# A change to a kernel

A Trainium2 kernel in raw Bass. Each change is traced through the code before it is run; then its result is given, and at the end why.

## The inputs

From the reference program:

~~~python
kernel_name = 'mk_gnn_resnorm_d4_gnn_r32_b39a66'
~~~

The reference program's inputs, by name, type and shape:

~~~text
x: float32 [3125, 256]
src: int32 [53125]
dst: int32 [53125]
edge_attr_8: float32 [53125, 8]
edge_weight: float32 [53125]
L0_gnn_W: float32 [4, 64, 256]
L0_gnn_attn: float32 [4, 128]
L1_gnn_W_in: float32 [256, 256]
L1_gnn_b_in: float32 [256]
L1_gnn_W1: float32 [3, 256, 256]
L1_gnn_b1: float32 [3, 256]
L1_gnn_g1: float32 [3, 256]
L1_gnn_be1: float32 [3, 256]
L1_gnn_W2: float32 [3, 256, 256]
L1_gnn_b2: float32 [3, 256]
L1_gnn_g_out: float32 [3, 256]
L1_gnn_b_out: float32 [3, 256]
L2_gnn_W: float32 [256, 256]
L2_gnn_b: float32 [256]
L3_gnn_W: float32 [256, 256]
L3_gnn_b: float32 [256]
~~~

## The kernel

This version passes the check below. Parts that the changes do not touch are left out, as marked.

~~~python
import concourse.bass as bass
from concourse import mybir
from contextlib import ExitStack, contextmanager
F32 = mybir.dt.float32
I32 = mybir.dt.int32
U32 = mybir.dt.uint32
ALU = mybir.AluOpType
ACT = mybir.ActivationFunctionType
AX = mybir.AxisListType
P = 128
N = 3125
E = 53125
D = 256
H, OUT = 4, 64
# ... lines 15 to 17 left out
NPAD = NT * P
LAST = N - (NT - 1) * P
EC = -(-E // P)
EFULL = E // EC
ETAIL = E - EFULL * EC
# ... lines 23 to 32 stand in the diff
REC = 4
HW = OUT + 1
ZW = H * HW
ZR = ZW + H
AW = ZW + 1
NEG = -1.0e30
SLOPE = 0.01
# ... lines 40 to 42 left out
DEN_EPS = 1e-9
NCOL = 512
CHUNKS = [(c, min(NCOL, NPAD - c)) for c in range(0, NPAD, NCOL)]
# ... lines 46 to 51 stand in the diff
        self.engine, self.sem, self.n = engine, sem, 0
    def __call__(self, instruction):
        instruction.then_inc(self.sem, 1)
        self.n += 1
    def wait(self):
        self.engine.wait_ge(self.sem, self.n)
    def step(self, instruction):
        self(instruction)
        self.wait()
def build(nc, A):
    stages = []
    @contextmanager
    def stage(*names):
        stages.append(names)
        sems = [nc.alloc_semaphore(f"{n}_{len(stages)}") for n in names]
        with nc.Block() as block:
            yield sems, block
        nc.clear_and_free_semaphores(sems)
        nc.all_engine_barrier()
# ... lines 71 to 77 stand in the diff
        def rows(t):
            return t.rearrange("(t p) f -> p t f", p=P)
        ident = sb("ident", [P, P])
        iota = sb("iota", [P, P])
        x = sb("x", [P, NT, D])
        acc = sb("acc", [P, NT + 1, AW])
        list_dst = sb("edges_by_dst", [P, BLOCKS, REC])
        list_src = sb("edges_by_src", [P, BLOCKS, REC])
        tile_dst = sb("tile_of_group_dst", [P, GROUPS], I32)
        tile_src = sb("tile_of_group_src", [P, GROUPS], I32)
        dst_score = sb("dst_score", [P, NT + 1, H])
        dinv = sb("dinv", [P, NT])
        stats = sb("node_stats", [P, NT, 6])
        meanvar = sb("node_meanvar", [P, NT, 2])
        rstd = sb("node_rstd", [P, NT])
# ... lines 93 to 98 stand in the diff
            weight = sb("weight", [P, EC], F32, pre)
            tile_f = sb("tile_f", [P, EC], F32, pre)
            part = sb("part", [P, EC], I32, pre)
# ... lines 102 to 107 left out
            groups_f = sb("groups_f", [P, NT], F32, pre)
            group_end = sb("group_end", [P, NT], F32, pre)
            offset = sb("offset", [P, NT + 1], F32, pre)
# ... lines 111 to 119 stand in the diff
            pos_stage = sb("pos_stage", [P, 2, SU], U32, pre)
            attr = sb("attr", [125, EA], F32, pre)
            attr_sum = sb("attr_sum", [P, 1], F32, pre)
# ... lines 123 to 125 left out
            ) as ((s_cleared, s_edges, s_const, s_pool, s_chain, s_counted, s_summed, s_read,
                   s_filled, s_x, s_attr, s_attr_sum, s_attr_all), block):
                sums = [ps.enter_context(nc.psum_tensor(f"sums{i}", [P, 2, 32], F32)) for i in range(2)]
                attr_all = ps.enter_context(nc.psum_tensor("attr_all", [P, 1], F32))
                @block.sync
                def _(sp):
                    sp.wait_ge(s_cleared, 1)
                    for name, to in (("dst", key_dst), ("src", key_src), ("edge_weight", weight)):
                        sp.dma_start(to[0:EFULL, :], A[name][0:EFULL * EC].rearrange("(p c) -> p c", c=EC)).then_inc(s_edges, 16)
# ... lines 135 to 159 left out
                def _(dve):
# ... lines 161 to 180 left out
                    def place(n, key, other, rec, pos, tile_of_group):
# ... lines 182 to 195 left out
                        ahead, total = sums[n][:, 0, 0:NT + 1], sums[n][:, 1, 0:NT]
# ... lines 197 to 208 left out
                        for t in range(NT + 1):
# ... lines 210 to 213 left out
                            if t < NT:
                                last(nc.vector.scalar_tensor_tensor(tile_g[:, :], group_id[:, :], group_end[:, t:t + 1],
                                                                    tile_g[:, :], ALU.is_ge, ALU.add))
# ... lines 217 to 223 stand in the diff
                    dve.wait_ge(s_attr_all, 1)
                    last.step(nc.vector.tensor_scalar(zero_mean[:, :], attr_all[:, :], 1.0 / (8 * E), 0.0, ALU.mult, ALU.mult))
                @block.tensor
                def _(pe):
                    pe.wait_ge(s_const, 2)
                    for n in range(2):
                        pe.wait_ge(s_counted, n + 1)
                        nc.tensor.matmul(sums[n][:, 0, 0:NT + 1], before[:, :], count[:, :], start=True, stop=True)
                        nc.tensor.matmul(sums[n][:, 1, 0:NT + 1], every[:, :], count[:, :],
# ... lines 233 to 239 stand in the diff
                    def _(dve):
                        def copy(col, h):
                            nc.vector.tensor_scalar(rec_stage[:, h, :, :], rec[:, bass.ds(col, SU), :], 1.0, None, ALU.mult).then_inc(s_staged, 1)
                            nc.vector.tensor_scalar(pos_stage[:, h, :], pos[:, bass.ds(col, SU)], 1.0, None, ALU.mult).then_inc(s_staged, 1)
                        for h in range(2):
                            copy(h * SU, h)
                        with dve.Fori(1, SITER) as it:
                            for h in range(2):
                                dve.wait_ge(s_scat[h], it * (16 * SU))
                                copy(it * (2 * SU) + h * SU, h)
                    @block.gpsimd
                    def _(pool):
                        with pool.Fori(0, SITER) as it:
                            for h in range(2):
                                pool.wait_ge(s_staged, it * 4 + 2 * h + 2)
                                pool.sem_inc(s_seen, 1)
                                for j in range(SU):
                                    pool.indirect_dma_start(to, bass.IndirectOffsetOnAxis(ap=pos_stage[:, h, j:j + 1], axis=0),
                                                            rec_stage[:, h, j, :], None).then_inc(s_scat[h], 16)
                        for h in range(2):
                            pool.wait_ge(s_scat[h], SITER * 16 * SU)
# ... lines 261 to 269 stand in the diff
        def layer_norm(dve, last, act_sem, sqrt_sem):
            for t in range(NT):
                last(nc.vector.bn_stats(stats[:, t, :], x[:, t, :]))
            last.wait()
            for t in range(NT):
                last(nc.vector.bn_aggr(meanvar[:, t, :], stats[:, t, :]))
            last.wait()
            dve.sem_inc(act_sem, 1)
# ... lines 278 to 282 left out
            last.wait()
# ... lines 284 to 297 left out
                def _(act):
                    for n, (k, t0, nt) in enumerate(units):
                        act.wait_ge(s_turned, n + 1)
                        nc.scalar.activation(xT[:, k, t0 * P:(t0 + nt) * P], turned[n % 4][:, 0:nt * P],
                                             ACT.Copy).then_inc(s_copied, 1)
        def project(tag, loads, width, finish, table, table_width):
            with ExitStack() as ps, stage("s_w", "s_prod", "s_fin", "s_stored") as ((s_w, s_prod, s_fin, s_stored), block):
# ... lines 305 to 326 left out
                def _(dve):
                    if loads:
                        dve.wait_ge(s_w, 16 * len(loads))
                    for t in range(NT):
# ... lines 331 to 396 stand in the diff
        def h0_rows(t, prod):
            if t is None:
# ... lines 399 to 423 left out
        with stage("s_out") as ((s_out,), block):
            @block.sync
            def _(sp):
# ... lines 427 to 439 stand in the diff
        def _(dve):
            nc.vector.memset(acc[:, :, :], 0.0).then_inc(s_clear, 1)
            dve.wait_ge(s_clear, 1)
def residual_norm(nc, stage, v, tag, acc, how):
    x, brow, dinv, rstd, meanvar, eps, big = (v[n] for n in ("x", "brow", "dinv", "rstd", "meanvar", "eps", "big"))
    A = v["A"]
    with stage("s_chain", "s_bias", "s_var", "s_std", "s_pre", "s_tanh") as ((s_chain, s_bias, s_var, s_std, s_pre, s_tanh), block):
        bias = {"unit": "L2_gnn_b", "tanh": "L3_gnn_b", None: None}[how]
        @block.sync
        def _(sp):
            if bias:
                sp.dma_start(brow[:, :], A[bias].rearrange("(a n) -> a n", a=1).broadcast_to([P, D])).then_inc(s_bias, 16)
                sp.wait_ge(s_bias, 16)
# ... lines 453 to 502 left out
def layer_mlp(nc, A, stage, v):
    l, xT, hT, acc, column, ident, sb, rows, node_d = (
# ... lines 505 to 519 left out
                def _(sp):
                    for k in range(KC):
                        sp.dma_start(w[m][:, k, 0:D], weights[m][l, k * P:(k + 1) * P, :]).then_inc(s_w, 16)
                    for i in range(3):
                        for k in range(KC):
                            sp.dma_start(column[:, 3 * m + i, k:k + 1],
                                         A[vectors[3 * m + i]][l, k * P:(k + 1) * P].rearrange("(p a) -> p a", a=1)).then_inc(s_vec, 16)
# ... lines 527 to 581 left out
            def _(act):
                for n, (t0, nt) in enumerate(units):
                    act.wait_ge(s_turned, n + 1)
                    nc.scalar.activation(acc[:, t0:t0 + nt, 0:D], turned[n % 4][:, 0:nt, :], ACT.Copy).then_inc(s_copied, 1)
            @block.sync
            def _(sp):
                if l < LAYERS - 1:
                    for t0 in range(0, NT, 5):
                        sp.wait_ge(s_copied, (t0 + 5 + 1) // 2)
                        sp.dma_start(rows(node_d)[:, t0:t0 + 5, :], acc[:, t0:t0 + 5, 0:D]).then_inc(s_stored, 16)
                    sp.wait_ge(s_stored, 16 * (NT // 5))
def attention(nc, A, stage, v):
    sb, rows, z_d, x, xT, big, acc, ident, iota, w_sb, w2_sb, gathered, select, slot_node, dst_score = (
        v[n] for n in ("sb", "rows", "z_d", "x", "xT", "big", "acc", "ident", "iota", "w_sb", "w2_sb", "gathered",
                       "select", "slot_node", "dst_score"))
    edges, tile_of_group, dinv = v["list_dst"], v["tile_dst"], v["dinv"]
    with ExitStack() as own:
        a_diag = sb("a_diag", [P, KC, 2 * H], F32, own)
        with ExitStack() as ps, stage("s_zero", "s_load", "s_prod", "s_x") as ((s_zero, s_load, s_prod, s_x), block):
# ... lines 601 to 603 left out
            def _(sp):
# ... lines 605 to 610 left out
                for h in range(H):
                    at = (h * OUT) % P
# ... lines 613 to 618 left out
            def _(dve):
                nc.vector.memset(a_diag[:, :, :], 0.0).then_inc(s_zero, 1)
                nc.vector.memset(xT[:, :, N:NPAD], 0.0).then_inc(s_zero, 1)
                nc.vector.memset(acc[:, :, :], 0.0)
                dve.wait_ge(s_prod, 1)
                nc.vector.tensor_copy(heads[:, :, :, OUT], score_w[:, :, 0:H])
                nc.vector.tensor_copy(w_sb[:, :, ZW:ZR], score_w[:, :, H:2 * H]).then_inc(s_x, 1)
                dve.wait_ge(s_x, 1)
            @block.tensor
            def _(pe):
                pe.wait_ge(s_load, 16 * (3 * KC + 2 * H))
                for m in range(KC):
                    for k in range(KC):
                        last = nc.tensor.matmul(score_w[:, m, :], w2_sb[:, k, m * P:(m + 1) * P], a_diag[:, k, :],
                                                start=k == 0, stop=k == KC - 1)
                last.then_inc(s_prod, 1)
# ... lines 635 to 637 left out
            return nc.vector.tensor_copy(big[:, t, 0:ZR], prod[:, 0:ZR])
        v["project"]("z", [], ZR, z_rows, z_d, ZW)
# ... lines 640 to 651 stand in the diff
            @block.vector
            def _(dve):
                nc.vector.memset(top[:, :, :], NEG)
                nc.vector.memset(peak[:, :, :], NEG * SLOPE)
# ... lines 656 to 794 stand in the diff
            def _(act):
                act.wait_ge(s_deg, 1)
                nc.scalar.activation(dinv[:, :], dinv[:, :], ACT.Sqrt).then_inc(s_root, 1)
                act.wait_ge(s_var, 1)
                nc.scalar.activation(v["rstd"][:, :], v["meanvar"][:, :, 1], ACT.Sqrt, bias=v["eps"][:, 0:1]).then_inc(s_std, 1)
            @block.vector
            def _(dve):
                last = Chain(dve, s_chain)
                last.step(nc.vector.tensor_scalar(dinv[:, :], acc[:, 0:NT, ZW], 1.0, None, ALU.add))
                dve.sem_inc(s_deg, 1)
                sums = acc[:, 0:NT, 0:ZW].rearrange("p t (q o) -> p t q o", q=H)
# ... lines 806 to 838 left out
~~~

## The check

Each version is built for the chip and then run in the instruction-level simulator with its race detector on. The run must end, and the outputs must be finite and agree with the reference within bounds. A version can fail by a data race, a semaphore race, a deadlock, NaN or inf, wrong values, a read of memory that it has not written, or a refusal by the build. The simulator fills memory that was never written with NaN and refuses most reads of bytes that still belong to an earlier tile.

## Change 1, to the kernel above

~~~diff
--- before.py
+++ after.py
@@ -23,10 +23,13 @@
 GROUP = 256
 BPG = GROUP // P
 GROUPS = (E + NT * (GROUP - 1)) // GROUP
-GPC = 4
+GPC = 2
 BPC = GPC * BPG
-ITER = GROUPS // (2 * GPC)
-assert GROUPS == ITER * 2 * GPC
+RING = 4
+GPI = RING * GPC
+BPI = GPI * BPG
+ITER = GROUPS // GPI
+assert GROUPS == ITER * GPI
 BLOCKS = GROUPS * BPG
 SLOTS = GROUPS * GROUP
 TRASH = NT
@@ -46,6 +49,10 @@
 SU = 8
 SITER = EC // (2 * SU)
 assert SITER * 2 * SU == EC
+SG = 4
+SB = SG * RING
+SPAIRS = EC // (2 * SB)
+assert SPAIRS * 2 * SB == EC and 2 * SPAIRS < ITER
 EA = E * 8 // 125
 class Chain:
     def __init__(self, engine, sem):
@@ -71,7 +78,8 @@
     dram = {n: nc.dram_tensor(n, s, F32).ap() for n, s in (
         ("list_by_dst", [SLOTS + EC, REC]), ("list_by_src", [SLOTS + EC, REC]),
         ("z_table", [NPAD, ZW]), ("node_table", [NPAD, D]))}
-    list_dst_d, list_src_d, z_d, node_d = (dram[n] for n in ("list_by_dst", "list_by_src", "z_table", "node_table"))
+    list_dst_d, list_src_d, z_d, node_d = (
+        dram[n] for n in ("list_by_dst", "list_by_src", "z_table", "node_table"))
     with ExitStack() as outer:
         def sb(name, shape, dt=F32, where=outer):
             return where.enter_context(nc.sbuf_tensor(name, shape, dt))
@@ -93,6 +101,8 @@
         zero_mean = sb("zero_times_mean", [P, 1])
         eps = sb("eps", [P, 1])
         brow = sb("bias_row", [P, D])
+        rec_src = sb("rec_src", [P, EC, REC])
+        pos_src = sb("pos_src", [P, EC], U32)
         with ExitStack() as pre:
             key_dst = sb("key_dst", [P, EC], I32, pre)
             key_src = sb("key_src", [P, EC], I32, pre)
@@ -111,9 +121,8 @@
             group_id = sb("group_id", [P, GROUPS], F32, pre)
             tile_g = sb("tile_g", [P, GROUPS], F32, pre)
             rec_dst = sb("rec_dst", [P, EC, REC], F32, pre)
-            rec_src = sb("rec_src", [P, EC, REC], F32, pre)
             pos_dst = sb("pos_dst", [P, EC], F32, pre)
-            pos_src = sb("pos_src", [P, EC], F32, pre)
+            pos_src_f = sb("pos_src_f", [P, EC], F32, pre)
             before = sb("before", [P, P], F32, pre)
             every = sb("every", [P, P], F32, pre)
             rec_stage = sb("rec_stage", [P, 2, SU, REC], F32, pre)
@@ -217,7 +226,8 @@
                         last.wait()
                         last(nc.vector.tensor_copy(tile_of_group[:, :], tile_g[:, :]))
                     place(0, key_dst, key_src, rec_dst, pos_dst, tile_dst)
-                    place(1, key_src, key_dst, rec_src, pos_src, tile_src)
+                    place(1, key_src, key_dst, rec_src, pos_src_f, tile_src)
+                    last.step(nc.vector.tensor_copy(pos_src[:, :], pos_src_f[:, :]))
                     dve.wait_ge(s_attr, 16)
                     last.step(nc.vector.reduce_sum(attr_sum[0:125, :], attr[:, :], AX.X))
                     dve.sem_inc(s_attr_sum, 1)
@@ -233,7 +243,7 @@
                                          start=True, stop=True).then_inc(s_summed, 1)
                     pe.wait_ge(s_attr_sum, 1)
                     nc.tensor.matmul(attr_all[:, :], every[:, :], attr_sum[:, :], start=True, stop=True).then_inc(s_attr_all, 1)
-            for rec, pos, to in ((rec_dst, pos_dst, list_dst_d), (rec_src, pos_src, list_src_d)):
+            for rec, pos, to in ((rec_dst, pos_dst, list_dst_d),):
                 with stage("s_staged", "s_scat0", "s_scat1", "s_seen") as ((s_staged, s_scat0, s_scat1, s_seen), block):
                     s_scat = (s_scat0, s_scat1)
                     @block.vector
@@ -261,9 +271,9 @@
         big = sb("big", [P, NT + 1, ZR])
         xT = sb("xT", [P, KC, NPAD])
         hT = big[:, :, :].rearrange("p t f -> p (t f)")[:, 0:KC * NPAD].rearrange("p (k n) -> p k n", k=KC)
-        gathered = sb("gathered", [P, 2, BPC, AW])
-        select = sb("select", [P, 2, BPC, P])
-        slot_node = sb("slot_node", [P, 2, BPC], U32)
+        gathered = sb("gathered", [P, RING, BPC, AW])
+        select = sb("select", [P, RING, BPC, P])
+        slot_node = sb("slot_node", [P, RING, BPC], U32)
         w_sb = sb("w_sb", [P, KC, ZR])
         w2_sb = sb("w2_sb", [P, KC, D])
         column = sb("column", [P, 8, KC])
@@ -331,66 +341,71 @@
                         dve.wait_ge(s_prod, t + 1)
                         finish(t, prod[t % 4]).then_inc(s_fin, 1)
         def aggregate(tag, edges, tile_of_group, weighted):
-            with ExitStack() as ps, stage("s_index", "s_seen", "s_gath0", "s_gath1", "s_select", "s_sum", "s_added") as (
-                    (s_index, s_seen, s_gath0, s_gath1, s_select, s_sum, s_added), block):
-                s_gath = (s_gath0, s_gath1)
-                total = [ps.enter_context(nc.psum_tensor(f"total{i}_{tag}", [P, 512], F32)) for i in range(GPC)]
+            with ExitStack() as ps, stage("s_index", "s_seen", "s_gath0", "s_gath1", "s_gath2", "s_gath3", "s_select",
+                                          "s_sum", "s_added") as (
+                    (s_index, s_seen, *s_gath, s_select, s_sum, s_added), block):
+                total = [ps.enter_context(nc.psum_tensor(f"total{i}_{tag}", [P, 512], F32)) for i in range(GPI)]
                 @block.scalar
                 def _(act):
                     with act.Fori(0, ITER) as it:
-                        for h in range(2):
-                            act.wait_ge(s_sum, it * (2 * GPC) + (h + 1) * GPC)
-                            nc.scalar.activation(slot_node[:, h, :], edges[:, bass.ds(it * (2 * BPC) + h * BPC, BPC), 0],
+                        for r in range(RING):
+                            act.wait_ge(s_sum, it * GPI + (r + 1) * GPC)
+                            nc.scalar.activation(slot_node[:, r, :], edges[:, bass.ds(it * BPI + r * BPC, BPC), 0],
                                                  ACT.Copy).then_inc(s_index, 1)
                 @block.gpsimd
                 def _(pool):
                     with pool.Fori(0, ITER) as it:
-                        for h in range(2):
-                            pool.wait_ge(s_index, it * 2 + h + 1)
+                        for r in range(RING):
+                            pool.wait_ge(s_index, it * RING + (r + 1))
                             pool.sem_inc(s_seen, 1)
                             for j in range(BPC):
-                                pool.indirect_dma_start(gathered[:, h, j, 0:D], None, node_d,
-                                                        bass.IndirectOffsetOnAxis(ap=slot_node[:, h, j:j + 1], axis=0)
-                                                        ).then_inc(s_gath[h], 16)
+                                pool.indirect_dma_start(gathered[:, r, j, 0:D], None, node_d,
+                                                        bass.IndirectOffsetOnAxis(ap=slot_node[:, r, j:j + 1], axis=0)
+                                                        ).then_inc(s_gath[r], 16)
                 @block.tensor
                 def _(pe):
-                    pe.sem_inc(s_sum, 2 * GPC)
+                    pe.sem_inc(s_sum, GPI)
                     with pe.Fori(0, ITER) as it:
-                        for h in range(2):
-                            pe.wait_ge(s_gath[h], it * (16 * BPC) + 16 * BPC)
-                            pe.wait_ge(s_select, it * (2 * BPC) + (h + 1) * BPC)
-                            for g in range(GPC):
-                                pe.wait_ge(s_added, it * (2 * GPC) + h * GPC + g + 1)
+                        for r in range(RING):
+                            pe.wait_ge(s_gath[r], it * (16 * BPC) + 16 * BPC)
+                            pe.wait_ge(s_select, it * BPI + (r + 1) * BPC)
+                            for g in range(r * GPC, (r + 1) * GPC):
+                                pe.wait_ge(s_added, it * GPI + (g + 1))
                                 for b in range(BPG):
-                                    j = g * BPG + b
-                                    last = nc.tensor.matmul(total[g][:, 0:D], select[:, h, j, :], gathered[:, h, j, 0:D],
+                                    j = (g - r * GPC) * BPG + b
+                                    last = nc.tensor.matmul(total[g][:, 0:D], select[:, r, j, :], gathered[:, r, j, 0:D],
                                                             start=b == 0, stop=b == BPG - 1)
                                 last.then_inc(s_sum, 1)
                 @block.vector
                 def _(dve):
-                    dve.sem_inc(s_added, GPC)
+                    def one_hots(it, r):
+                        dve.wait_ge(s_sum, it * GPI + (r + 1) * GPC)
+                        for j in range(BPC):
+                            at = edges[:, bass.ds(it * BPI + (r * BPC + j), 1), :]
+                            if weighted:
+                                one = nc.vector.tensor_scalar(select[:, r, j, :], iota[:, :], at[:, 0, 1:2], at[:, 0, 2:3],
+                                                              ALU.is_equal, ALU.mult)
+                            else:
+                                one = nc.vector.tensor_scalar(select[:, r, j, :], iota[:, :], at[:, 0, 1:2], None, ALU.is_equal)
+                            one.then_inc(s_select, 1)
+                    def add(it, r):
+                        for g in range(r * GPC, (r + 1) * GPC):
+                            group = it * GPI + g
+                            t = dve.value_load(tile_of_group[0:1, bass.ds(group, 1)], min_val=0, max_val=TRASH)
+                            dve.wait_ge(s_sum, group + (GPI + 1))
+                            dve.wait_ge(s_added, group + GPI)
+                            nc.vector.tensor_tensor(acc[:, bass.ds(t, 1), 0:D], total[g][:, 0:D],
+                                                    acc[:, bass.ds(t, 1), 0:D], ALU.add).then_inc(s_added, 1)
+                    dve.sem_inc(s_added, GPI)
                     with dve.Fori(0, ITER) as it:
-                        for h in range(2):
-                            dve.wait_ge(s_sum, it * (2 * GPC) + (h + 1) * GPC)
-                            for j in range(BPC):
-                                block_ = it * (2 * BPC) + (h * BPC + j)
-                                if weighted:
-                                    one = nc.vector.tensor_scalar(select[:, h, j, :], iota[:, :],
-                                                                  edges[:, bass.ds(block_, 1), 1],
-                                                                  edges[:, bass.ds(block_, 1), 2], ALU.is_equal, ALU.mult)
-                                else:
-                                    one = nc.vector.tensor_scalar(select[:, h, j, :], iota[:, :],
-                                                                  edges[:, bass.ds(block_, 1), 1], None, ALU.is_equal)
-                                one.then_inc(s_select, 1)
-                            for g in range(GPC):
-                                group = it * (2 * GPC) + (h * GPC + g)
-                                t = dve.value_load(tile_of_group[0:1, bass.ds(group, 1)], min_val=0, max_val=TRASH)
-                                dve.wait_ge(s_sum, group + (2 * GPC + 1))
-                                dve.wait_ge(s_added, group + GPC)
-                                nc.vector.tensor_tensor(acc[:, bass.ds(t, 1), 0:D], total[g][:, 0:D],
-                                                        acc[:, bass.ds(t, 1), 0:D], ALU.add).then_inc(s_added, 1)
-        reload_lists(nc, stage, list_dst, list_src, list_dst_d, list_src_d)
+                        for r in range(RING):
+                            one_hots(it, r)
+                            if r:
+                                add(it, r - 1)
+                        add(it, RING - 1)
+        reload_list(nc, stage, list_dst, list_dst_d)
         attention(nc, A, stage, locals())
+        reload_list(nc, stage, list_src, list_src_d)
         to_feature_major(x, "h0")
         bias_load = lambda name: (brow[:, :], A[name].rearrange("(a n) -> a n", a=1).broadcast_to([P, D]))
         load_w = lambda to, w: [(to[:, k, 0:D], w[k * P:(k + 1) * P, :]) for k in range(KC)]
@@ -427,13 +442,12 @@
                 sp.dma_start(A["out"][0:(NT - 1) * P, :].rearrange("(t p) f -> p t f", p=P), x[:, 0:NT - 1, :]).then_inc(s_out, 16)
                 sp.dma_start(A["out"][(NT - 1) * P:N, :], x[0:LAST, NT - 1, :]).then_inc(s_out, 16)
                 sp.wait_ge(s_out, 32)
-def reload_lists(nc, stage, list_dst, list_src, list_dst_d, list_src_d):
-    with stage("s_lists") as ((s_lists,), block):
+def reload_list(nc, stage, to, of):
+    with stage("s_list") as ((s_list,), block):
         @block.sync
         def _(sp):
-            for to, of in ((list_dst, list_dst_d), (list_src, list_src_d)):
-                sp.dma_start(to[:, :, :], of[0:SLOTS, :].rearrange("(b p) w -> p b w", p=P)).then_inc(s_lists, 16)
-            sp.wait_ge(s_lists, 32)
+            sp.dma_start(to[:, :, :], of[0:SLOTS, :].rearrange("(b p) w -> p b w", p=P)).then_inc(s_list, 16)
+            sp.wait_ge(s_list, 16)
 def clear(nc, stage, acc):
     with stage("s_clear") as ((s_clear,), block):
         @block.vector
@@ -640,12 +654,15 @@
         top = sb("top", [P, NT + 1, H], F32, own)
         peak = sb("peak", [P, NT + 1, H], F32, own)
         masked = sb("masked", [P, H, GROUP], F32, own)
-        miss = sb("miss", [P, GROUP], F32, own)
+        miss = sb("miss", [P, 2, GROUP], F32, own)
+        rec_stage = sb("rec_stage_src", [P, 2, SB, REC], F32, own)
+        pos_stage = sb("pos_stage_src", [P, 2, SB], U32, own)
+        rec_src, pos_src = v["rec_src"], v["pos_src"]
         select_t = sb("select_t", [P, GROUP], F32, own)
         block_top = sb("block_top", [P, H], F32, own)
         node_side = sb("node_side", [P, 2 * H], F32, own)
         raised = sb("raised", [P, H], F32, own)
-        keep = sb("keep", [P, H], F32, own)
+        keep = sb("keep", [P, 2, H], F32, own)
         logit = sb("logit", [P, BPG, H], F32, own)
         logit2 = sb("logit2", [P, BPG, H], F32, own)
         with stage("s_init") as ((s_init,), block):
@@ -656,139 +673,235 @@
                 nc.vector.memset(gathered[:, :, :, ZW:AW], 1.0)
                 nc.vector.tensor_copy(dst_score[:, 0:NT, :], big[:, 0:NT, ZW:ZR]).then_inc(s_init, 1)
                 dve.wait_ge(s_init, 1)
-        names = ("s_index", "s_seen", "s_gath0", "s_gath1", "s_hot", "s_miss", "s_masked", "s_turned", "s_top", "s_chain",
-                 "s_nodes", "s_keep", "s_seln", "s_side", "s_logit", "s_exp", "s_row", "s_sum", "s_added")
+        names = ("s_index", "s_seen", "s_gath0", "s_gath1", "s_gath2", "s_gath3", "s_hot", "s_miss", "s_masked", "s_hot_t",
+                 "s_masked_t", "s_chain", "s_nodes", "s_keep", "s_select_t", "s_side", "s_logit", "s_exp", "s_row",
+                 "s_sum", "s_scaled", "s_added", "s_stage0", "s_stage1", "s_scat0", "s_scat1")
         with ExitStack() as ps, stage(*names) as (
-                (s_index, s_seen, s_gath0, s_gath1, s_hot, s_miss, s_masked, s_turned, s_top, s_chain,
-                 s_nodes, s_keep, s_seln, s_side, s_logit, s_exp, s_row, s_sum, s_added), block):
-            s_gath = (s_gath0, s_gath1)
+                (s_index, s_seen, s_gath0, s_gath1, s_gath2, s_gath3, s_hot, s_miss, s_masked, s_hot_t,
+                 s_masked_t, s_chain, s_nodes, s_keep, s_select_t, s_side, s_logit, s_exp, s_row,
+                 s_sum, s_scaled, s_added, s_stage0, s_stage1, s_scat0, s_scat1), block):
+            s_gath, s_stage, s_scat = (s_gath0, s_gath1, s_gath2, s_gath3), (s_stage0, s_stage1), (s_scat0, s_scat1)
             masked_t = ps.enter_context(nc.psum_tensor("masked_t", [P, H, GROUP], F32))
-            hot_t = ps.enter_context(nc.psum_tensor("hot_t", [P, GROUP], F32))
+            hot_t = ps.enter_context(nc.psum_tensor("hot_t", [P, 512], F32))
             side = ps.enter_context(nc.psum_tensor("side", [P, BPG, 2 * H], F32))
-            total = ps.enter_context(nc.psum_tensor("total", [P, 512], F32))
+            total = [ps.enter_context(nc.psum_tensor(f"total{i}", [P, 512], F32)) for i in range(2)]
+            def wait(engine, sem, value):
+                if not isinstance(value, int) or value > 0:
+                    engine.wait_ge(sem, value)
+            def place_of(g):
+                g = g % GPI
+                return g // GPC, (g % GPC) * BPG
+            def turns(engine, body):
+                body(0, first=True, last=False)
+                with engine.Fori(1, ITER - 1) as it:
+                    body(it, first=False, last=False)
+                body(ITER - 1, first=False, last=True)
+            @block.sync
+            def _(sp):
+                def load(i, h):
+                    col = i * (2 * SB) + h * SB
+                    sp.dma_start(rec_stage[:, h, :, :], rec_src[:, bass.ds(col, SB), :]).then_inc(s_stage[h], 16)
+                    sp.dma_start(pos_stage[:, h, :], pos_src[:, bass.ds(col, SB)]).then_inc(s_stage[h], 16)
+                for h in range(2):
+                    load(0, h)
+                with sp.Fori(1, SPAIRS) as i:
+                    for h in range(2):
+                        sp.wait_ge(s_scat[h], i * (16 * SB))
+                        load(i, h)
             @block.gpsimd
             def _(pool):
-                with pool.Fori(0, ITER) as it:
-                    for h in range(2):
-                        pool.wait_ge(s_index, it * 2 + h + 1)
+                def turn(it, h, pair):
+                    for r in range(RING):
+                        pool.wait_ge(s_index, it * RING + (r + 1))
                         pool.sem_inc(s_seen, 1)
                         for j in range(BPC):
-                            pool.indirect_dma_start(gathered[:, h, j, 0:ZW], None, z_d,
-                                                    bass.IndirectOffsetOnAxis(ap=slot_node[:, h, j:j + 1], axis=0)
-                                                    ).then_inc(s_gath[h], 16)
+                            pool.indirect_dma_start(gathered[:, r, j, 0:ZW], None, z_d,
+                                                    bass.IndirectOffsetOnAxis(ap=slot_node[:, r, j:j + 1], axis=0)
+                                                    ).then_inc(s_gath[r], 16)
+                        if pair is not None:
+                            if r == 0:
+                                pool.wait_ge(s_stage[h], pair * 32 + 32)
+                                pool.sem_inc(s_seen, 1)
+                            for j in range(r * SG, (r + 1) * SG):
+                                pool.indirect_dma_start(
+                                    v["list_src_d"], bass.IndirectOffsetOnAxis(ap=pos_stage[:, h, j:j + 1], axis=0),
+                                    rec_stage[:, h, j, :], None).then_inc(s_scat[h], 16)
+                turn(0, 0, None)
+                with pool.Fori(0, SPAIRS) as pair:
+                    for h in range(2):
+                        turn(pair * 2 + (h + 1), h, pair)
+                for it in range(2 * SPAIRS + 1, ITER):
+                    turn(it, 0, None)
+                for h in range(2):
+                    pool.wait_ge(s_scat[h], 16 * SB * SPAIRS)
             @block.scalar
             def _(act):
-                with act.Fori(0, ITER) as it:
-                    for h in range(2):
-                        act.wait_ge(s_sum, it * (2 * GPC) + (h + 1) * GPC)
-                        nc.scalar.activation(slot_node[:, h, :], edges[:, bass.ds(it * (2 * BPC) + h * BPC, BPC), 0],
-                                             ACT.Copy).then_inc(s_index, 1)
-                        act.wait_ge(s_gath[h], it * (16 * BPC) + 16 * BPC)
-                        for g in range(GPC):
-                            n = it * (2 * GPC) + (h * GPC + g)
-                            act.wait_ge(s_miss, n + 1)
-                            act.wait_ge(s_sum, n + 2 * GPC)
-                            for b in range(BPG):
-                                for q in range(H):
-                                    ins = nc.scalar.activation(
-                                        masked[:, q, b * P:(b + 1) * P], miss[:, b * P:(b + 1) * P], ACT.Identity,
-                                        bias=gathered[:, h, g * BPG + b, q * HW + OUT:q * HW + HW])
-                            ins.then_inc(s_masked, 1)
-                            act.wait_ge(s_turned, n * 2 + 1)
-                            nc.scalar.activation(select_t[:, :], hot_t[:, :], ACT.Copy).then_inc(s_seln, 1)
-                            act.wait_ge(s_nodes, n + 1)
-                            nc.scalar.activation(keep[:, :], raised[:, :], ACT.Exp).then_inc(s_keep, 1)
-                            act.wait_ge(s_logit, n + 1)
-                            nc.scalar.activation(
-                                gathered[:, h, g * BPG:(g + 1) * BPG, 0:ZW].rearrange("p b (q o) -> p b q o", q=H)[:, :, :, OUT],
-                                logit[:, :, :], ACT.Exp).then_inc(s_exp, 1)
+                def index(it, r):
+                    nc.scalar.activation(slot_node[:, r, :], edges[:, bass.ds(it * BPI + r * BPC, BPC), 0],
+                                         ACT.Copy).then_inc(s_index, 1)
+                def mask_scores(it, g):
+                    n = it * GPI + g
+                    r, b0 = place_of(g)
+                    act.wait_ge(s_gath[r], (it + g // GPI) * (16 * BPC) + 16 * BPC)
+                    act.wait_ge(s_miss, n + 1)
+                    wait(act, s_masked_t, n)
+                    for b in range(BPG):
+                        for q in range(H):
+                            ins = nc.scalar.activation(masked[:, q, b * P:(b + 1) * P], miss[:, g % 2, b * P:(b + 1) * P],
+                                                       ACT.Identity, bias=gathered[:, r, b0 + b, q * HW + OUT:q * HW + HW])
+                    ins.then_inc(s_masked, 1)
+                def copy_hot(it, g):
+                    n = it * GPI + g
+                    act.wait_ge(s_hot_t, n + 1)
+                    wait(act, s_side, n)
+                    nc.scalar.activation(select_t[:, :], hot_t[:, 0:GROUP], ACT.Copy).then_inc(s_select_t, 1)
+                def body(it, first, last):
+                    for g in range(GPI):
+                        n = it * GPI + g
+                        r, b0 = place_of(g)
+                        if not (last and g == GPI - 1):
+                            mask_scores(it, g + 1)
+                        act.wait_ge(s_nodes, n + 1)
+                        wait(act, s_added, n - 1)
+                        nc.scalar.activation(keep[:, g % 2, :], raised[:, :], ACT.Exp).then_inc(s_keep, 1)
+                        if not (last and g == GPI - 1):
+                            copy_hot(it, g + 1)
+                        act.wait_ge(s_logit, n + 1)
+                        nc.scalar.activation(
+                            gathered[:, r, b0:b0 + BPG, 0:ZW].rearrange("p b (q o) -> p b q o", q=H)[:, :, :, OUT],
+                            logit[:, :, :], ACT.Exp).then_inc(s_exp, 1)
+                        if g % GPC == 0:
+                            c = (g // GPC - 1) % RING
+                            ahead = 1 if g else 0
+                            if not (last and ahead):
+                                wait(act, s_sum, n)
+                                index(it + ahead, c)
+                for r in range(RING - 1):
+                    index(0, r)
+                mask_scores(0, 0)
+                copy_hot(0, 0)
+                turns(act, body)
             @block.tensor
             def _(pe):
-                pe.sem_inc(s_sum, 2 * GPC)
-                with pe.Fori(0, ITER) as it:
-                    for h in range(2):
-                        for g in range(GPC):
-                            n = it * (2 * GPC) + (h * GPC + g)
-                            pe.wait_ge(s_hot, n + 1)
-                            for b in range(BPG):
-                                ins = nc.tensor.transpose(hot_t[:, b * P:(b + 1) * P], select[:, h, g * BPG + b, :], ident[:, :])
-                            ins.then_inc(s_turned, 1)
-                            pe.wait_ge(s_masked, n + 1)
-                            for q in range(H):
-                                for b in range(BPG):
-                                    ins = nc.tensor.transpose(masked_t[:, q, b * P:(b + 1) * P],
-                                                              masked[:, q, b * P:(b + 1) * P], ident[:, :])
-                            ins.then_inc(s_turned, 1)
-                            pe.wait_ge(s_seln, n + 1)
-                            pe.wait_ge(s_nodes, n + 1)
-                            for b in range(BPG):
-                                ins = nc.tensor.matmul(side[:, b, :], select_t[:, b * P:(b + 1) * P], node_side[:, :],
-                                                       start=True, stop=True)
-                            ins.then_inc(s_side, 1)
-                            pe.wait_ge(s_row, n + 1)
-                            pe.wait_ge(s_added, n + 1)
-                            for b in range(BPG):
-                                ins = nc.tensor.matmul(total[:, 0:AW], select[:, h, g * BPG + b, :],
-                                                       gathered[:, h, g * BPG + b, :], start=b == 0, stop=b == BPG - 1)
-                            ins.then_inc(s_sum, 1)
+                def turn_hot(it, g):
+                    n = it * GPI + g
+                    r, b0 = place_of(g)
+                    pe.wait_ge(s_hot, n + 1)
+                    wait(pe, s_select_t, n)
+                    for b in range(BPG):
+                        ins = nc.tensor.transpose(hot_t[:, b * P:(b + 1) * P], select[:, r, b0 + b, :], ident[:, :])
+                    ins.then_inc(s_hot_t, 1)
+                def turn_masked(it, g):
+                    n = it * GPI + g
+                    pe.wait_ge(s_masked, n + 1)
+                    wait(pe, s_nodes, n)
+                    for q in range(H):
+                        for b in range(BPG):
+                            ins = nc.tensor.transpose(masked_t[:, q, b * P:(b + 1) * P],
+                                                      masked[:, q, b * P:(b + 1) * P], ident[:, :])
+                    ins.then_inc(s_masked_t, 1)
+                def body(it, first, last):
+                    for g in range(GPI):
+                        n = it * GPI + g
+                        r, b0 = place_of(g)
+                        end = last and g == GPI - 1
+                        if not end:
+                            turn_hot(it, g + 1)
+                        pe.wait_ge(s_select_t, n + 1)
+                        pe.wait_ge(s_nodes, n + 1)
+                        wait(pe, s_logit, n)
+                        for b in range(BPG):
+                            ins = nc.tensor.matmul(side[:, b, :], select_t[:, b * P:(b + 1) * P], node_side[:, :],
+                                                   start=True, stop=True)
+                        ins.then_inc(s_side, 1)
+                        if not end:
+                            turn_masked(it, g + 1)
+                        pe.wait_ge(s_row, n + 1)
+                        wait(pe, s_added, n - 1)
+                        for b in range(BPG):
+                            ins = nc.tensor.matmul(total[g % 2][:, 0:AW], select[:, r, b0 + b, :],
+                                                   gathered[:, r, b0 + b, :], start=b == 0, stop=b == BPG - 1)
+                        ins.then_inc(s_sum, 1)
+                turn_hot(0, 0)
+                turn_masked(0, 0)
+                turns(pe, body)
             @block.vector
             def _(dve):
-                dve.sem_inc(s_added, 1)
-                dve.sem_inc(s_chain, 1)
-                STEPS = 8
-                with dve.Fori(0, ITER) as it:
-                    for h in range(2):
-                        for g in range(GPC):
-                            n = it * (2 * GPC) + (h * GPC + g)
-                            c = [n * STEPS + 1]
-                            def link(ins):
-                                ins.then_inc(s_chain, 1)
-                                c[0] = c[0] + 1
-                                dve.wait_ge(s_chain, c[0])
-                            t = dve.value_load(tile_of_group[0:1, bass.ds(n, 1)], min_val=0, max_val=TRASH)
-                            dve.wait_ge(s_sum, n + 2 * GPC)
-                            for b in range(BPG):
-                                at = edges[:, bass.ds(n * BPG + b, 1), 1]
-                                ins = nc.vector.tensor_scalar(select[:, h, g * BPG + b, :], iota[:, :], at, None, ALU.is_equal)
-                            ins.then_inc(s_hot, 1)
-                            for b in range(BPG):
-                                at = edges[:, bass.ds(n * BPG + b, 1), 1]
-                                ins = nc.vector.tensor_scalar(miss[:, b * P:(b + 1) * P], iota[:, :], at, NEG,
-                                                              ALU.not_equal, ALU.mult)
-                            ins.then_inc(s_miss, 1)
-                            dve.wait_ge(s_turned, n * 2 + 2)
-                            link(nc.vector.tensor_reduce(block_top[:, :], masked_t[:, :, :], AX.X, ALU.max))
-                            link(nc.vector.tensor_tensor(top[:, bass.ds(t, 1), :], top[:, bass.ds(t, 1), :], block_top[:, :], ALU.max))
-                            link(nc.vector.tensor_tensor(block_top[:, :], top[:, bass.ds(t, 1), :],
-                                                         dst_score[:, bass.ds(t, 1), :], ALU.add))
-                            link(nc.vector.scalar_tensor_tensor(node_side[:, H:2 * H], block_top[:, :], SLOPE, block_top[:, :],
-                                                                ALU.mult, ALU.max))
-                            nc.vector.tensor_scalar(node_side[:, 0:H], dst_score[:, bass.ds(t, 1), :], 1.0, None, ALU.mult)
-                            link(nc.vector.tensor_tensor(raised[:, :], peak[:, bass.ds(t, 1), :], node_side[:, H:2 * H],
-                                                         ALU.subtract))
-                            nc.vector.tensor_scalar(peak[:, bass.ds(t, 1), :], node_side[:, H:2 * H], 1.0, None, ALU.mult).then_inc(s_nodes, 1)
-                            dve.wait_ge(s_side, n + 1)
-                            scores = gathered[:, h, g * BPG:(g + 1) * BPG, 0:ZW].rearrange("p b (q o) -> p b q o", q=H)
-                            link(nc.vector.tensor_tensor(logit[:, :, :], scores[:, :, :, OUT], side[:, :, 0:H], ALU.add))
-                            link(nc.vector.scalar_tensor_tensor(logit2[:, :, :], logit[:, :, :], SLOPE, logit[:, :, :],
-                                                                ALU.mult, ALU.max))
-                            link(nc.vector.tensor_tensor(logit2[:, :, :], logit2[:, :, :], side[:, :, H:2 * H], ALU.subtract))
-                            nc.vector.tensor_scalar(logit[:, :, :], logit2[:, :, :], 0.0, None, ALU.min).then_inc(s_logit, 1)
-                            dve.wait_ge(s_exp, n + 1)
-                            for b in range(BPG):
-                                row = scores[:, b, :, :]
-                                ins = nc.vector.tensor_tensor(row[:, :, 0:OUT], row[:, :, 0:OUT],
-                                                              row[:, :, OUT:HW].broadcast_to([P, H, OUT]), ALU.mult)
-                            ins.then_inc(s_row, 1)
-                            dve.wait_ge(s_keep, n + 1)
-                            sums = acc[:, bass.ds(t, 1), 0:ZW].rearrange("p a (q o) -> p (a q) o", q=H)
-                            dve.wait_ge(s_added, n + 1)
-                            nc.vector.tensor_tensor(sums, sums, keep[:, :].rearrange("p (q a) -> p q a", a=1).broadcast_to([P, H, HW]),
-                                                    ALU.mult).then_inc(s_top, 1)
-                            dve.wait_ge(s_top, n + 1)
-                            dve.wait_ge(s_sum, n + (2 * GPC + 1))
-                            nc.vector.tensor_tensor(acc[:, bass.ds(t, 1), :], total[:, 0:AW], acc[:, bass.ds(t, 1), :],
-                                                    ALU.add).then_inc(s_added, 1)
+                LINKS = 8
+                def one_hots(it, g):
+                    n = it * GPI + g
+                    r, b0 = place_of(g)
+                    wait(dve, s_sum, n - (GPI - 1))
+                    wait(dve, s_masked, n - 1)
+                    for b in range(BPG):
+                        at = edges[:, bass.ds(n * BPG + b, 1), 1]
+                        ins = nc.vector.tensor_scalar(select[:, r, b0 + b, :], iota[:, :], at, None, ALU.is_equal)
+                    ins.then_inc(s_hot, 1)
+                    for b in range(BPG):
+                        at = edges[:, bass.ds(n * BPG + b, 1), 1]
+                        ins = nc.vector.tensor_scalar(miss[:, g % 2, b * P:(b + 1) * P], iota[:, :], at, NEG,
+                                                      ALU.not_equal, ALU.mult)
+                    ins.then_inc(s_miss, 1)
+                def add(n, g, t):
+                    dve.wait_ge(s_keep, n + 1)
+                    wait(dve, s_added, n)
+                    sums = acc[:, bass.ds(t, 1), 0:ZW].rearrange("p a (q o) -> p (a q) o", q=H)
+                    nc.vector.tensor_tensor(sums, sums,
+                                            keep[:, g % 2, :].rearrange("p (q a) -> p q a", a=1).broadcast_to([P, H, HW]),
+                                            ALU.mult).then_inc(s_scaled, 1)
+                    dve.wait_ge(s_scaled, n + 1)
+                    dve.wait_ge(s_sum, n + 1)
+                    nc.vector.tensor_tensor(acc[:, bass.ds(t, 1), :], total[g % 2][:, 0:AW], acc[:, bass.ds(t, 1), :],
+                                            ALU.add).then_inc(s_added, 1)
+                def tile_of(n):
+                    return dve.value_load(tile_of_group[0:1, bass.ds(n, 1)], min_val=0, max_val=TRASH)
+                def body(it, first, last):
+                    before = None if first else tile_of(it * GPI - 1)
+                    for g in range(GPI):
+                        n = it * GPI + g
+                        r, b0 = place_of(g)
+                        c = [n * LINKS]
+                        def link(ins):
+                            ins.then_inc(s_chain, 1)
+                            c[0] = c[0] + 1
+                            dve.wait_ge(s_chain, c[0])
+                        t = tile_of(n)
+                        dve.wait_ge(s_masked_t, n + 1)
+                        link(nc.vector.tensor_reduce(block_top[:, :], masked_t[:, :, :], AX.X, ALU.max))
+                        link(nc.vector.tensor_tensor(top[:, bass.ds(t, 1), :], top[:, bass.ds(t, 1), :], block_top[:, :], ALU.max))
+                        link(nc.vector.tensor_tensor(block_top[:, :], top[:, bass.ds(t, 1), :],
+                                                     dst_score[:, bass.ds(t, 1), :], ALU.add))
+                        nc.vector.tensor_scalar(node_side[:, 0:H], dst_score[:, bass.ds(t, 1), :], 1.0, None, ALU.mult)
+                        link(nc.vector.scalar_tensor_tensor(node_side[:, H:2 * H], block_top[:, :], SLOPE, block_top[:, :],
+                                                            ALU.mult, ALU.max))
+                        wait(dve, s_keep, n)
+                        link(nc.vector.tensor_tensor(raised[:, :], peak[:, bass.ds(t, 1), :], node_side[:, H:2 * H],
+                                                     ALU.subtract))
+                        nc.vector.tensor_scalar(peak[:, bass.ds(t, 1), :], node_side[:, H:2 * H], 1.0, None,
+                                                ALU.mult).then_inc(s_nodes, 1)
+                        if not (first and g == 0):
+                            add(n - 1, (g - 1) % GPI, before)
+                        before = t
+                        if not (last and g >= GPI - 2):
+                            one_hots(it, g + 2)
+                        dve.wait_ge(s_side, n + 1)
+                        scores = gathered[:, r, b0:b0 + BPG, 0:ZW].rearrange("p b (q o) -> p b q o", q=H)
+                        link(nc.vector.tensor_tensor(logit2[:, :, :], scores[:, :, :, OUT], side[:, :, 0:H], ALU.add))
+                        link(nc.vector.scalar_tensor_tensor(logit2[:, :, :], logit2[:, :, :], SLOPE, logit2[:, :, :],
+                                                            ALU.mult, ALU.max))
+                        link(nc.vector.tensor_tensor(logit2[:, :, :], logit2[:, :, :], side[:, :, H:2 * H], ALU.subtract))
+                        nc.vector.tensor_scalar(logit[:, :, :], logit2[:, :, :], 0.0, None, ALU.min).then_inc(s_logit, 1)
+                        dve.wait_ge(s_exp, n + 1)
+                        for b in range(BPG):
+                            row = scores[:, b, :, :]
+                            ins = nc.vector.tensor_tensor(row[:, :, 0:OUT], row[:, :, 0:OUT],
+                                                          row[:, :, OUT:HW].broadcast_to([P, H, OUT]), ALU.mult)
+                        ins.then_inc(s_row, 1)
+                    if last:
+                        add(n, GPI - 1, before)
+                one_hots(0, 0)
+                one_hots(0, 1)
+                turns(dve, body)
         rden = sb("rden", [P, NT, H], F32, own)
         with stage("s_chain", "s_deg", "s_root", "s_var", "s_std") as ((s_chain, s_deg, s_root, s_var, s_std), block):
             @block.scalar
~~~

### Trace

1. The hunks, in order.
- Constants: GPC 4→2, RING=4, GPI=8, BPI=16, SG=4, SB=16, SPAIRS.
- `rec_src` and `pos_src` move from `pre` to the outer scope. `pos_src_f` is new in `pre`, with a cast to `pos_src`.
- The scatter stage now handles `dst` only.
- `gathered`, `select` and `slot_node` become four-slot rings.
- `aggregate`: eight PSUM `total` tensors, four gather semaphores, adds one slot late.
- `reload_lists` is split; the `src` reload follows `attention`.
- `attention`: `miss` and `keep` doubled, `hot_t` 512 wide, two `total`, a software pipeline across groups, and the `src` scatter inside it (`s_stage`, `s_scat`).

2. Constants. EC = ceil(53125/128) = 416. GROUPS = (53125+25·255)//256 = 232. ITER = 232/8 = 29, and 29·8 = 232. SPAIRS = 416/32 = 13, with 13·32 = 416 and 26 < 29. All asserts hold. BPC is 4, so the ring has 16 blocks, as the old 2·8 had.

3. Space. Outer growth is 6656+1664 B; `own` grows by about 1.7 KiB; `pre` gains only 1664 B for `pos_src_f`. The large tensors (x 25600, acc 27144, lists 14848, big 27456, xT 25600, gathered 16704, select 8192) sum to about 146 KB, well below 208 KiB. In `aggregate`, eight 2 KiB tensors are exactly eight banks. Every printed PSUM tensor belongs to a stage-local `ps`. In `attention`: masked_t 2 banks, hot_t 1, side 1, total 2, hence 6.

4. Could `side` (64 B) share a bank with `total0`? Packed without alignment, the old `total` would start at 4096+1024+64 = 5184, and its 1044-byte matmul output would cross 6144. The Trainium skill's PSUM page limits a matmul output to one bank, and that version passes, so a full-bank tensor is evidently aligned. Then hot_t, side, total0 and total1 take separate banks.

5. Preparation. Who writes `pos_src`? `last.step(nc.vector.tensor_copy(pos_src[:, :], pos_src_f[:, :]))`, after `place` has executed a `last.wait()` covering its chain. The writers of `rec_src` are in left-out lines, but the old scatter read all its columns under the same name. The stage barrier precedes `attention`, and `locals()` carries both names and `list_src_d`.

6. `aggregate`. s_sum and s_added start at 8.
- ACT at it=1, r=0 waits for 10: groups 0 and 1 done, exactly slot 0's users. At it=28, r=3 it waits for 232, that is groups through 223.
- PE group n waits s_added ≥ n+1, so add n−8 has freed bank n%8. s_gath[r] ≥ 64·it+64 is the full count of four DMAs; the next four need that slot's s_sum.
- DVE add of group 5 waits s_sum ≥ 14 (matmul 5 done) and s_added ≥ 13 (adds 0–4).
- Does the late add stall PE? `one_hots(1,0)` follows `add(0,3)`, and PE at n=8 waits for it through s_select, while its s_added wait needs only add 0; `add(0,3)` itself needs no matmul past group 7. No cycle.

7. `attention`, ACT index ring. Slots 0–2 are indexed first; body g=0 gives slot 3 after s_sum ≥ n. At it=1 that is 8, so groups 6 and 7 are done. At g=2 slot 0 of it+1 needs s_sum ≥ 8it+2, its last two users. The order is r=0,1,2,3 every turn, so Pool's `it * RING + (r + 1)` names the right copy. In the last turn only index(28,3) runs; the total is 116 = 29·4.

8. Buffers, group n:
- miss[g%2]: the writer waits s_masked ≥ n−1, so its reader n−2 is finished.
- masked: ACT waits s_masked_t ≥ n. masked_t: PE waits s_nodes ≥ n, behind the reduce.
- hot_t: PE waits s_select_t ≥ n. select_t: ACT waits s_side ≥ n.
- side: PE waits s_logit ≥ n. total[g%2]: PE waits s_added ≥ n−1, so add n−2 is done.
- raised: DVE waits s_keep ≥ n. keep[g%2]: ACT waits s_added ≥ n−1.
- select: reuse at n needs s_sum ≥ n−7, so group n−8 is done.

9. Same-engine hazards on DVE. `peak` is written with only s_nodes; does the next `raised` read it unordered? DVE waits s_side ≥ n+1, and PE raised that after s_nodes ≥ n+1, so the write is complete. `logit` is rewritten after s_exp. `logit2` is linked, and its last reader is covered through s_logit then s_exp. Links per group: reduce, top, block_top, node_side, raised, and three on logit2, which is eight = LINKS. `acc` is ordered by s_scaled and s_added.

10. DVE reads `gathered` scores without waiting on s_gath. s_side ≥ n+1 follows s_select_t ≥ n+1, which ACT raises after `mask_scores` waited on the gather. That chain orders the read.

11. Deadlock by hand.
- n=0: DVE one_hots 0 and 1; ACT mask 0; PE turn_hot 0, turn_masked 0; ACT copy_hot 0; DVE raises s_nodes to 1, then one_hots 2, whose s_masked ≥ 1 is met. PE turn_hot 1 and side 0 proceed; ACT mask 1, keep 0, copy_hot 1 (s_side ≥ 1) follow. PE turn_masked 1, then total 0 after s_row.
- n=1: DVE passes s_masked_t ≥ 2, raises s_nodes, then add(0) needs s_sum ≥ 1, which PE reaches without anything from DVE group 1.
- Middle, n=100: add(99) needs s_sum ≥ 100; PE body 99 needs s_added ≥ 98, met in DVE body 99. ACT's index wait s_sum ≥ n needs only PE body n−1.
- n=231: the next-group work is skipped and `add(n, GPI - 1, before)` closes.

12. `src` scatter. Pool turns are 0, then pair·2+h+1 = 1..26, then 27 and 28: all 29. s_stage rises 32 per load, and Pool waits 32·pair+32, the full count of both DMAs; the Trainium skill's DMA page says only the full count means landed. SP reloads half h after s_scat[h] ≥ 256·i, which is 16 scatters finished. The last Pool wait is 3328 = 16·16·13. The reload comes two stages later. SP's dynamic SBUF source is element-aligned, same dtype, so no cast.

13. Register use: the first, looped and last bodies call `value_load` 8, 9 and 9 times, where the old body had 8. The allocator's limit is not visible; only two values are live at a time.

14. Weighing: no race, cycle or bad index remains. The riskiest access is the gather into a ring slot that DVE and PE still used, closed by `wait(act, s_sum, n)` before `index`. A residual doubt is the builder's handling of dynamic SP DMAs and registers. The forecast is a pass.

Verdict before the run: it passes the check (chance of passing: 83 in 100).

### Result

The version passed the check.

## Why change 1 passed

A near version failed with a data race:

~~~text
RaceCondition: Single-core race (core 0)
WRITE(spare) without proper synchronization with prior op WRITE(spare) that updates s_scat0_7 to 16, but this WRITE only waited on s_scat0_7 >= 0. Both are SDMA packets (numbered per (queue, engine) ring, over the whole run, in the order their producers registered them): prior is packet #416 on SWDGE queue 0 (qPoolDynamic) engine 0; current is packet #417 on SWDGE queue 0 (qPoolDynamic) engine 0: same ring (engine 0), but no packet from #416 up to (not including) #417 carries DMB or WB, and a bit on the later packet itself orders nothing before it. Remedy: DMB or WB on the earlier packet (or o [cut]
[cut]
~~~

From that version to this one:

~~~diff
--- before.py
+++ after.py
@@ -78,7 +78,7 @@
     dram = {n: nc.dram_tensor(n, s, F32).ap() for n, s in (
         ("list_by_dst", [SLOTS + EC, REC]), ("list_by_src", [SLOTS + EC, REC]),
-        ("z_table", [NPAD, ZW]), ("node_table", [NPAD, D]), ("spare", [P, REC]))}
-    list_dst_d, list_src_d, z_d, node_d, spare_d = (
-        dram[n] for n in ("list_by_dst", "list_by_src", "z_table", "node_table", "spare"))
+        ("z_table", [NPAD, ZW]), ("node_table", [NPAD, D]))}
+    list_dst_d, list_src_d, z_d, node_d = (
+        dram[n] for n in ("list_by_dst", "list_by_src", "z_table", "node_table"))
     with ExitStack() as outer:
         def sb(name, shape, dt=F32, where=outer):
@@ -658,7 +658,5 @@
         rec_stage = sb("rec_stage_src", [P, 2, SB, REC], F32, own)
         pos_stage = sb("pos_stage_src", [P, 2, SB], U32, own)
-        zero_rec = sb("zero_rec", [P, REC], F32, own)
-        slot_number = sb("slot_number", [P, 1], U32, own)
-        rec_src, pos_src, spare_d = v["rec_src"], v["pos_src"], v["spare_d"]
+        rec_src, pos_src = v["rec_src"], v["pos_src"]
         select_t = sb("select_t", [P, GROUP], F32, own)
         block_top = sb("block_top", [P, H], F32, own)
@@ -669,11 +667,7 @@
         logit2 = sb("logit2", [P, BPG, H], F32, own)
         with stage("s_init") as ((s_init,), block):
-            @block.gpsimd
-            def _(pool):
-                nc.gpsimd.iota(slot_number[:, :], [[1, 1]], 0, channel_multiplier=1)
             @block.vector
             def _(dve):
                 nc.vector.memset(top[:, :, :], NEG)
-                nc.vector.memset(zero_rec[:, :], 0.0)
                 nc.vector.memset(peak[:, :, :], NEG * SLOPE)
                 nc.vector.memset(gathered[:, :, :, ZW:AW], 1.0)
@@ -705,10 +699,14 @@
             @block.sync
             def _(sp):
-                with sp.Fori(0, SPAIRS) as i:
+                def load(i, h):
+                    col = i * (2 * SB) + h * SB
+                    sp.dma_start(rec_stage[:, h, :, :], rec_src[:, bass.ds(col, SB), :]).then_inc(s_stage[h], 16)
+                    sp.dma_start(pos_stage[:, h, :], pos_src[:, bass.ds(col, SB)]).then_inc(s_stage[h], 16)
+                for h in range(2):
+                    load(0, h)
+                with sp.Fori(1, SPAIRS) as i:
                     for h in range(2):
-                        sp.wait_ge(s_scat[h], i * (16 * SB) + 16)
-                        col = i * (2 * SB) + h * SB
-                        sp.dma_start(rec_stage[:, h, :, :], rec_src[:, bass.ds(col, SB), :]).then_inc(s_stage[h], 16)
-                        sp.dma_start(pos_stage[:, h, :], pos_src[:, bass.ds(col, SB)]).then_inc(s_stage[h], 16)
+                        sp.wait_ge(s_scat[h], i * (16 * SB))
+                        load(i, h)
             @block.gpsimd
             def _(pool):
@@ -729,8 +727,4 @@
                                     v["list_src_d"], bass.IndirectOffsetOnAxis(ap=pos_stage[:, h, j:j + 1], axis=0),
                                     rec_stage[:, h, j, :], None).then_inc(s_scat[h], 16)
-                for h in range(2):
-                    pool.indirect_dma_start(
-                        spare_d, bass.IndirectOffsetOnAxis(ap=slot_number[:, 0:1], axis=0),
-                        zero_rec[:, :], None).then_inc(s_scat[h], 16)
                 turn(0, 0, None)
                 with pool.Fori(0, SPAIRS) as pair:
@@ -740,5 +734,5 @@
                     turn(it, 0, None)
                 for h in range(2):
-                    pool.wait_ge(s_scat[h], 16 * SB * SPAIRS + 16)
+                    pool.wait_ge(s_scat[h], 16 * SB * SPAIRS)
             @block.scalar
             def _(act):
~~~

The place most exposed is the `src` scatter folded into the attention stage: DMAs write DRAM with only count waits between them.

The near version first issued, for each `h`, an indirect DMA of `zero_rec` to `spare_d` at `slot_number[:, 0:1]`. Both trips read the same `slot_number`, which `iota` fills once in the earlier stage, so both DMAs name the same rows. No wait stands between them. The message names this pair: both are `WRITE(spare)`, packets #416 and #417 on one ring, and the later waited only on `s_scat0_7 >= 0`. The DMA skill page states the rule: two DMAs through one engine or queue are not ordered; only a full completion count orders them.

Those writes primed `s_scat[h]` by 16 for the wait `i * (16 * SB) + 16`. This version peels the first loads: `load(0, h)` without a wait, then `sp.Fori(1, SPAIRS)` waiting for `i * (16 * SB)`, which is 256 at i=1, all 16 scatters of that half. `spare` is gone, and so is the pair.

Reuse of the staging halves stays closed by that wait and by Pool's `pair * 32 + 32`, the full count of two loads. The 16 real scatters from one load of a half are also unordered among themselves; they must hit distinct rows. The lines forming `pos_src_f` are left out; the pass shows no overlap was found.

On a chip. No chip run of this version is shown, and a pass in the simulator leaves that open.

The trace in hindsight. Step 12 decided it: the peeled loads and the counts 256, 32 and 3328 recount correctly. It did not ask whether two scatters can write one row, the near version's fault.

Step 3 is false in "`pre` gains only 1664 B for `pos_src_f`": `pre` also loses `rec_src` (6656 B) and the old `pos_src` (1664 B), a net loss of 6656 B.

Step 11 is false in "PE body 99 needs `s_added` ≥ 98, met in DVE body 99": the 98th add is `add(97)`, issued in DVE body 98. No cycle either way.

Step 4 guessed the PSUM placement, and step 5 leaned on left-out writers of `rec_src`. The pass settles, for the build and simulator, step 13's register doubt and step 14's dynamic DMA doubt.

To carry over. Where a change adds several indirect scatter DMAs to one DRAM tensor, check whether any two can name the same row without a full-count wait between them, including DMAs that exist only to prime a semaphore.
